# A change to a kernel

A Trainium2 kernel in raw Bass. Each change is traced through the code before it is run; then its result is given, and at the end why.

## The inputs

From the reference program:

~~~python
kernel_name = 'mk_conv_seq_d1_conv_nchw512_026e51'
_drawn_inputs = setup_inputs
def setup_inputs(seed: int = 0):
    np.random.seed(seed)
    _w = jnp.asarray
    def _rec_inputs():
        import jax
        import jax.numpy as jnp
        _gk = jax.random.key(seed)
        x = -0.000125 + 0.9999 * jax.random.normal(jax.random.fold_in(_gk, 1), (16, 512, 64, 64), jnp.float32)
        return x
    x = _rec_inputs()
    def _L0_conv_setup():
        import jax, jax.numpy as jnp
        import numpy as np
        B, C, H, W = (16, 512, 64, 64)
        CQ = C // 8
        NEG_INF = -1e+30
        key = jax.random.key(seed)
        ks = jax.random.split(key, 8)
        x = jax.random.normal(ks[0], (B, C, H, W), dtype=jnp.float32)
        Wq = jax.random.normal(ks[1], (CQ, C), dtype=jnp.float32) * 0.02
        bq = jnp.zeros((CQ,), dtype=jnp.float32)
        Wk = jax.random.normal(ks[2], (CQ, C), dtype=jnp.float32) * 0.02
        bk = jnp.zeros((CQ,), dtype=jnp.float32)
        Wv = jax.random.normal(ks[3], (C, C), dtype=jnp.float32) * 0.02
        bv = jnp.zeros((C,), dtype=jnp.float32)
        gamma = jnp.array([0.5], dtype=jnp.float32)
        return {'x': x, 'Wq': Wq, 'bq': bq, 'Wk': Wk, 'bk': bk, 'Wv': Wv, 'bv': bv, 'gamma': gamma}
    _L0_conv_all = _L0_conv_setup()
    _L0_conv_in = {k: v for k, v in _L0_conv_all.items() if k in ('Wq', 'bq', 'Wk', 'bk', 'Wv', 'bv', 'gamma', )}
    del _L0_conv_all
    return {
        "x": x,
        "L0_conv_Wq": _L0_conv_in["Wq"],
        "L0_conv_bq": _L0_conv_in["bq"],
        "L0_conv_Wk": _L0_conv_in["Wk"],
        "L0_conv_bk": _L0_conv_in["bk"],
        "L0_conv_Wv": _L0_conv_in["Wv"],
        "L0_conv_bv": _L0_conv_in["bv"],
        "L0_conv_gamma": _L0_conv_in["gamma"],
    }
def setup_inputs(seed=0):
    import zlib
    import numpy as np
    out = dict(_drawn_inputs(seed))
    spreads = {'L0_conv_bq': (0.0, 0.461), 'L0_conv_bk': (0.0, 0.8), 'L0_conv_bv': (0.0, 0.1)}
    factors = {}
    for name, (base, spread) in spreads.items():
        noise = np.random.default_rng([zlib.crc32(name.encode()), seed]).standard_normal(out[name].shape)
        drawn = base * np.exp(spread * noise) if base else spread * noise
        out[name] = jnp.asarray(drawn.astype(out[name].dtype))
    for name, factor in factors.items():
        out[name] = (out[name] * factor).astype(out[name].dtype)
    return out
~~~

## The kernel

This version passes the check below. Lines that stand in the diff are not repeated here, as marked.

~~~python
from contextlib import ExitStack
import concourse.bass as bass
from concourse import mybir
ALU = mybir.AluOpType
ACT = mybir.ActivationFunctionType
F32 = mybir.dt.float32
F32R = mybir.dt.float32r
F16 = mybir.dt.float16
I32 = mybir.dt.int32
AX_X = mybir.AxisListType.X
RMAX = bass.bass_isa.ReduceOp.max
P = 128
NEG_INF = -1e30
P_SCALE = 2.0 ** 12
V_EXP = 14
MANT = 1 << 23
def criss_cross(nc, x, wqk_t, bqk, wv_t, wv, bv, gamma, out):
    B, C, H, W = x.shape
    CH = C // P
    CQ = wqk_t.shape[1] // 2
    HALF = H // 2
    PIX = H * W
    assert CQ == 64 and H == W == 64 and C == CH * P and bqk.shape[0] == P
    UNITS = 8
    ROWS = HALF // UNITS
    SPLITS = HALF // 2
    GROUPS = HALF // 4
    SET = 8
    SETS = HALF // SET
    APPLY = [("row", 0)] + [("col", g) for g in range(SETS)] + [("row", g) for g in range(1, SETS)]
    TILES = SET * len(APPLY)
# ... lines 32 to 37 stand in the diff
    v_dram = nc.dram_tensor("v_dram", (H, PITCH, 2 * C), F16, kind="Internal").ap()
    with ExitStack() as ctx:
        def sb(name, shape, dt):
            return ctx.enter_context(nc.sbuf_tensor(name, shape, dt))
        def sem(name):
            return ctx.enter_context(nc.semaphore(name))
        xs = sb("xs", [P, CH, H, W], F32)
        wv_hi = sb("wv_hi", [P, CH, C], F32R)
# ... lines 46 to 52 stand in the diff
        pt = sb("pt", [P, 2, 2, SET, P], F16)
        ident = sb("ident", [P, P], F32)
        own = sb("own", [P, 64], F32)
        neg_inf = sb("neg_inf", [P, 1], F32)
        zero = sb("zero", [P, 1], F32)
        tick = sb("tick", [P, 2], F32)
        bqk_sb = sb("bqk_sb", [P, 1], F32)
        gamma_sb = sb("gamma_sb", [P, 1], F32)
        bv_sb = sb("bv_sb", [P, CH], F32)
        gbv = sb("gbv", [P, CH], F32)
        gsc = sb("gsc", [P, 1], F32)
        l1 = sb("l1", [P, CH], F32)
        l1p = sb("l1p", [P, 1], F32)
        l1_all = sb("l1_all", [P, 1], F32)
        amax_u = sb("amax_u", [P, UNITS], F32)
        amax_p = sb("amax_p", [P, 1], F32)
        amax_all = sb("amax_all", [P, 1], F32)
        bound = sb("bound", [P, 1], F32)
        expo = sb("expo", [P, 1], I32)
        v_mul = sb("v_mul", [P, 1], F32)
        v_inv = sb("v_inv", [P, 1], F32)
        out_mul = sb("out_mul", [P, 1], F32)
        m_row = sb("m_row", [P, HALF], F32)
        m_col = sb("m_col", [P, HALF], F32)
        t_row = sb("t_row", [P, HALF], F32)
        mj_row = sb("mj_row", [P, HALF], F32)
        mj_col = sb("mj_col", [P, HALF], F32)
        r_row = sb("r_row", [P, HALF], F32)
        r_col = sb("r_col", [P, HALF], F32)
        def shared(*tensors):
            made = []
            for name, shape, dt in tensors[:-1]:
                with nc.sbuf_tensor(name, shape, dt) as t:
# ... lines 86 to 93 stand in the diff
            pass
        with nc.sbuf_tensor("k_high", [P, PIX], F32R) as k_high, \
                nc.sbuf_tensor("k_low", [P, PIX], F32R) as k_low:
            pass
        v_high = sb("v_high", [P, HALF // 2, 2, C], F16)
# ... lines 99 to 105 stand in the diff
        ident_zero = sem("ident_zero")
        ident_made = sem("ident_made")
        own_step = sem("own_step")
        l1_step = sem("l1_step")
        x_loaded = [sem(f"x_loaded{i}") for i in range(UNITS)]
# ... lines 111 to 116 stand in the diff
        k_copied = sem("k_copied")
        q_turned = sem("q_turned")
        s_mm = sem("s_mm")
        s_out = sem("s_out")
        amax_step = sem("amax_step")
        amax_done = sem("amax_done")
        stat = sem("stat")
        scale_step = sem("scale_step")
        shifted = sem("shifted")
        exped = sem("exped")
        probs = sem("probs")
        v_mm = sem("v_mm")
        v_hi = sem("v_hi")
        v_lo = sem("v_lo")
        v_stored = sem("v_stored")
# ... lines 132 to 137 stand in the diff
        added = sem("added")
        def ap(base, dims):
            return bass.AP(base.tensor, base.offset, [base.ap[0], *[list(d) for d in dims]])
        def x_rows(r, n):
# ... lines 142 to 149 stand in the diff
            return ap(part[:, t:t + 1], [(HALF, 2), (1, 2), (W, H)])
        def unit_pairs(t, b, i):
            chans = t[b].rearrange("(c p) h w -> p c h w", p=P)
            rows = [slice(a * HALF + ROWS * i, a * HALF + ROWS * (i + 1)) for a in range(2)]
            return [(chans[:, :, r, :].rearrange("p c h w -> p c (h w)"),
                     xs[:, :, r, :].rearrange("p c h w -> p c (h w)")) for r in rows]
        def over_line(stats):
            return stats[:].unsqueeze(2).to_broadcast([P, HALF, 64])
        def transposed(g, a, k):
            pairs = ps[64 * k:64 * k + 64, PT_BANK + g % 2, :].rearrange("p (i n) -> p i n", n=P)
            return pairs[:, :, 64 * a:64 * a + 64]
# ... lines 161 to 171 stand in the diff
            def load(b, i):
                for src, dst in unit_pairs(x, b, i):
                    sp.dma_start(dst, src).then_inc(x_loaded[i], 16)
            sp.dma_start(wqk_sb[:], wqk_t.rearrange("(c p) n -> p c n", p=P)).then_inc(w_loaded, 16)
            sp.dma_start(bqk_sb[:], bqk).then_inc(w_loaded, 16)
            sp.dma_start(gamma_sb[:], gamma).then_inc(w_loaded, 16)
            sp.dma_start(bv_sb[:], bv).then_inc(w_loaded, 16)
            load(0, 0)
            sp.dma_start(wv_t_sb[:], wv_t.rearrange("(c p) n -> p c n", p=P)).then_inc(w_loaded, 16)
            sp.dma_start(wv_sb[:], wv.rearrange("(c p) n -> p c n", p=P)).then_inc(w_loaded, 16)
            for i in range(1, UNITS):
                load(0, i)
            def image(b, following):
                for i in range(UNITS):
                    for part, made in ((k_high, qk_hi), (k_low, qk_lo)):
                        sp.wait_ge(made, b * UNITS + i + 1)
                        sp.dma_start(unit_pixels(part[0:64], i).bitcast(F32),
                                     unit_pixels(part[64:128], i).bitcast(F32)).then_inc(k_copied, 16)
                for t in range(HALF):
                    sp.wait_ge(v_hi, b * HALF + t + 1)
                    sp.wait_ge(v_lo, b * HALF + t + 1)
                    for a in range(2):
                        sp.dma_start(v_dram[2 * t + a, 0:W, :],
                                     v_tile(t)[64 * a:64 * a + 64].rearrange("p s c -> p (s c)")
                                     ).then_inc(v_stored, 16)
                sp.wait_ge(v_stored, b * (HALF * 32) + HALF * 32)
                for n in range(HALF // 2):
                    if n >= RING:
                        sp.wait_ge(out_mm, b * TILES + COL_FROM + 2 * (n - RING) + 2)
                    for a in range(2):
                        sp.dma_start(
                            v_ring[64 * a:64 * a + 64, n % RING].rearrange("p t s c -> p (t s c)"),
                            v_dram[:, a * HALF + 2 * n:a * HALF + 2 * n + 2, :].rearrange("h t c -> h (t c)"),
                        ).then_inc(col_loaded[n % RING], 16)
                for i in range(UNITS + LAG):
                    if i < UNITS:
                        sp.wait_ge(added, b * TILES + max(COL_TO, HALF + ROWS * (i + 1)))
                        for dst, src in unit_pairs(out, b, i):
                            sp.dma_start(dst, src).then_inc(stored[i], 16)
                    if i >= LAG and following:
                        sp.wait_ge(stored[i - LAG], b * 32 + 32)
                        load(b + 1, i - LAG)
            with sp.Fori(0, B - 1) as b:
                image(b, True)
            image(B - 1, False)
            for i in range(UNITS):
                sp.wait_ge(stored[i], 32 * B)
        @block.tensor
        def _(pe):
            pe.wait_ge(w_split, 4)
            pe.wait_ge(consts, 3)
            pe.wait_ge(ident_made, 1)
            def products(dst, chunks):
                for c, (lh, ll, rh, rl) in enumerate(chunks):
                    pe.matmul(dst, lh, rh, start=(c == 0), stop=False)
                    pe.matmul(dst, lh, rl, start=False, stop=False)
                    last = pe.matmul(dst, ll, rh, start=False, stop=(c == CH - 1))
# ... lines 229 to 243 stand in the diff
                for n in range(2 * GROUPS):
                    if n >= 2:
                        pe.wait_ge(s_out, b * 2 * GROUPS + n - 1)
                    for k in range(4):
                        t = 4 * (n % GROUPS) + k
                        dst = ps[:, S_BANK + 2 * (n % 2) + k // 2, 256 * (k % 2):256 * (k % 2) + 256]
                        pair = t - k % 2
                        if n < GROUPS:
                            queries = q_parts[:, P * t:P * t + P]
                            keys = [part[:, P * pair:P * pair + 2 * P] for part in (k_high, k_low)]
                        else:
                            queries = q_cols[:, t]
                            keys = [col_keys(pair, part) for part in (k_high, k_low)]
# ... lines 257 to 275 stand in the diff
                                            src[:, t:t + 2, :].rearrange("p k u -> p (k u)"), ident[:])
                    last.then_inc(pt_mm, 1)
                pe.wait_ge(probs, b * 2 + 2)
                transposes(0)
                for g, (kind, n) in enumerate(APPLY):
                    if g + 1 < len(APPLY):
                        transposes(g + 1)
                    pe.wait_ge(pt_hi, b * len(APPLY) + g + 1)
                    pe.wait_ge(pt_lo, b * len(APPLY) + g + 1)
                    for k in range(SET):
                        t, i = SET * n + k, SET * g + k
                        if i >= 4:
                            pe.wait_ge(added, b * TILES + i - 3)
# ... lines 289 to 298 stand in the diff
                            else:
                                dst = ap(ps[:, OUT_BANK + i % 4, 64 * c:64 * c + 1], [(256, 2), (1, 64)])
                            v_high_part, v_low_part = (v[:, part, P * c:P * c + P] for part in range(2))
                            p_high, p_low = (pt[:, g % 2, part, k] for part in range(2))
                            pe.matmul(dst, v_high_part, p_high, start=True, stop=False)
                            pe.matmul(dst, v_high_part, p_low, start=False, stop=False)
                            last = pe.matmul(dst, v_low_part, p_high, start=False, stop=True)
                        last.then_inc(out_mm, 1)
        @block.scalar
        def _(act):
            act.wait_ge(w_loaded, 16 * 6)
            act.activation(wqk_hi[:], wqk_sb[:], ACT.Copy).then_inc(w_split, 1)
# ... lines 311 to 335 stand in the diff
                    tile_step, half_step = (P, 64) if n < GROUPS else (64, P)
                    for a in range(2):
                        src = ap(ps[64 * a:64 * a + 64, S_BANK + 2 * (n % 2), half_step * a:half_step * a + 1],
                                 [(512, 2), (256 + tile_step, 2), (1, 64)])
                        t = 4 * (n % GROUPS)
                        last = act.activation(
                            dst[64 * a:64 * a + 64, t:t + 4, :].rearrange("p (i k) u -> p i k u", i=2), src, ACT.Copy)
# ... lines 343 to 354 stand in the diff
                        s = (s_row, s_col)[n]
                        act.activation(s[:], s[:], ACT.Exp).then_inc(exped, 1)
                for g in range(len(APPLY)):
# ... lines 358 to 367 stand in the diff
            dve.memset(neg_inf[:], NEG_INF).then_inc(consts, 1)
            dve.wait_ge(w_loaded, 16 * 6)
            dve.wait_ge(w_split, 2)
            dve.tensor_tensor(wqk_lo[:], wqk_sb[:], wqk_hi[:].bitcast(F32), ALU.subtract).then_inc(w_split, 1)
            dve.tensor_tensor(wv_lo[:], wv_t_sb[:], wv_hi[:].bitcast(F32), ALU.subtract).then_inc(w_split, 1)
            dve.tensor_reduce(l1[:], wv_sb[:], AX_X, ALU.add, apply_absolute_value=True).then_inc(l1_step, 1)
            dve.wait_ge(l1_step, 1)
            dve.tensor_reduce(l1p[:], l1[:], AX_X, ALU.max).then_inc(l1_step, 1)
            dve.tensor_scalar(gbv[:], bv_sb[:], gamma_sb[:, 0:1], None, ALU.mult).then_inc(consts, 1)
            dve.tensor_scalar(gsc[:], gamma_sb[:], 1.0 / P_SCALE, None, ALU.mult).then_inc(l1_step, 1)
# ... lines 378 to 403 stand in the diff
                            out=unit_pixels(dst, i), in0=ps[lo:lo + 64, QK_BANK + i % 2, :],
# ... lines 405 to 412 stand in the diff
                dve.wait_ge(amax_step, b * (UNITS + 1) + UNITS)
                dve.tensor_reduce(amax_p[:], amax_u[:], AX_X, ALU.max).then_inc(amax_step, 1)
                dve.wait_ge(amax_done, b + 1)
                dve.tensor_scalar(bound[:], amax_all[:], l1_all[:, 0:1], 2.0 ** -90, ALU.mult,
                                  ALU.max).then_inc(scale_step, 1)
                dve.wait_ge(scale_step, b * 4 + 1)
                dve.tensor_scalar(expo[:], bound[:].bitcast(I32), 0x7F800000, None,
                                  ALU.bitwise_and).then_inc(scale_step, 1)
                dve.wait_ge(scale_step, b * 4 + 2)
                dve.tensor_scalar(v_inv[:].bitcast(I32), expo[:], float(-V_EXP * MANT), None, ALU.add)
                dve.tensor_scalar(v_mul[:].bitcast(I32), expo[:], -1.0, float((254 + V_EXP) * MANT), ALU.mult,
                                  ALU.add).then_inc(scale_step, 1)
# ... lines 425 to 435 stand in the diff
                        dve.wait_ge(s_out, b * 2 * GROUPS + 2 * GROUPS)
                        dve.tensor_reduce(m_row[:], s_row[:], AX_X, ALU.max).then_inc(stat, 1)
                        dve.copy_predicated(s_col[:], ap(own[:], [(0, HALF), (1, 64)]).bitcast(I32),
                                            ap(neg_inf[:], [(0, HALF), (0, 64)])).then_inc(stat, 1)
                        step(2)
                        dve.tensor_reduce(m_col[:], s_col[:], AX_X, ALU.max).then_inc(stat, 1)
                        step(3)
                        swap(t_row, m_col).then_inc(stat, 1)
                        step(4)
                        dve.tensor_tensor(mj_row[:], m_row[:], t_row[:], ALU.max).then_inc(stat, 1)
                        step(5)
                        swap(mj_col, mj_row).then_inc(stat, 1)
                        step(6)
                    if j in (1, 2):
                        s, m = ((s_row, mj_row), (s_col, mj_col))[j - 1]
                        dve.tensor_tensor(s[:], s[:], over_line(m), ALU.subtract).then_inc(shifted, 1)
                    if j == EXP_AT + 2:
                        dve.wait_ge(exped, b * 2 + 2)
                        dve.tensor_reduce(m_row[:], s_row[:], AX_X, ALU.add)
                        dve.tensor_reduce(m_col[:], s_col[:], AX_X, ALU.add).then_inc(stat, 1)
                        step(7)
                        swap(t_row, m_col).then_inc(stat, 1)
                        step(8)
                        dve.tensor_tensor(mj_row[:], m_row[:], t_row[:], ALU.add).then_inc(stat, 1)
                        step(9)
                        dve.reciprocal(r_row[:], mj_row[:]).then_inc(stat, 1)
                        step(10)
                        dve.tensor_scalar(mj_row[:], r_row[:], P_SCALE, None, ALU.mult).then_inc(stat, 1)
                        step(11)
                        swap(mj_col, mj_row).then_inc(stat, 1)
                        step(12)
# ... lines 467 to 498 stand in the diff
        def _(pool):
            pool.memset(ident[:], 0.0).then_inc(ident_zero, 1)
            pool.memset(zero[:], 0.0).then_inc(ident_zero, 1)
            pool.memset(own[:], 0.0).then_inc(ident_zero, 1)
            pool.wait_ge(ident_zero, 3)
            pool.affine_select(out=ident[:], in_=ident[:], compare_op=ALU.not_equal, fill=1.0, base=0,
                               pattern=[[-1, P]], channel_multiplier=1).then_inc(ident_made, 1)
            pool.wait_ge(ident_made, 1)
            for q in range(4):
                if q:
                    pool.wait_ge(own_step, q)
                part = own[32 * q:32 * q + 32, :]
                pool.affine_select(out=part, in_=part, compare_op=ALU.not_equal, fill=1.0, base=q % 2,
                                   pattern=[[-1, 64]], channel_multiplier=2).then_inc(own_step, 1)
# ... lines 513 to 524 stand in the diff
                                 [(P, ROWS), (HALF, 2), (1, HALF)]).bitcast(F32)
                        dst = ap(q_cols[:, 0, HALF * a + ROWS * i:HALF * a + ROWS * i + 1],
# ... lines 527 to 540 stand in the diff
    import concourse.bacc as bacc
    from concourse.bass_utils import run_bass_kernel_spmd
    nc = bacc.Bacc("TRN2", target_bir_lowering=False, num_devices=1)
    wq, wk, wv = (np.asarray(w) for w in (L0_conv_Wq, L0_conv_Wk, L0_conv_Wv))
    given = {
        "x": np.asarray(x),
        "wqk_t": np.concatenate([wq.T, wk.T], axis=1),
        "bqk": np.concatenate([np.asarray(L0_conv_bq), np.asarray(L0_conv_bk)]).reshape(-1, 1),
        "wv_t": wv.T,
        "wv": wv,
        "bv": np.asarray(L0_conv_bv).reshape(-1, 128).T,
        "gamma": np.broadcast_to(np.asarray(L0_conv_gamma).reshape(1, 1), (128, 1)),
    }
    arrays = {f"{name}_dram": np.ascontiguousarray(a) for name, a in given.items()}
    args = [nc.dram_tensor(name, a.shape, mybir.dt.from_np(a.dtype), kind="ExternalInput").ap()
            for name, a in arrays.items()]
    shape, dtype = _OUT
    args.append(nc.dram_tensor("out_dram", shape, mybir.dt.from_np(np.dtype(dtype)), kind="ExternalOutput").ap())
    criss_cross(nc, *args)
    return run_bass_kernel_spmd(nc, [arrays], core_ids=[0]).results[0]["out_dram"]
~~~

## The check

Each version is built for the chip and then run in the instruction-level simulator with its race detector on. The run must end, and the outputs must be finite and agree with the reference within bounds. A version can fail by a data race, a semaphore race, a deadlock, NaN or inf, wrong values, a read of memory that it has not written, or a refusal by the build. The simulator fills memory that was never written with NaN and refuses most reads of bytes that still belong to an earlier tile.

## Change 1, to the kernel above

~~~diff
--- before.py
+++ after.py
@@ -32,6 +32,10 @@
     COL_FROM, COL_TO = 8, 8 + HALF
     LAG = 2
     EXP_AT = 3
+    EARLY = 4
+    QK_SLOTS = 4
+    POOL_QK = (0, 4, 8, 12)
+    AHEAD = 3
     STATS = 12
     RING = 4
     PITCH = W + 2
@@ -46,7 +50,6 @@
         wv_lo = sb("wv_lo", [P, CH, C], F32R)
         wqk_hi = sb("wqk_hi", [P, CH, P], F32R)
         wqk_lo = sb("wqk_lo", [P, CH, P], F32R)
-        split_hi = sb("split_hi", [P, 2, 2, CH, P], F32R)
         split_lo = sb("split_lo", [P, 2, 2, CH, P], F32R)
         s_row = sb("s_row", [P, HALF, 64], F32)
         s_col = sb("s_col", [P, HALF, 64], F32)
@@ -86,8 +89,13 @@
                     made.append(t)
             name, shape, dt = tensors[-1]
             return made + [sb(name, shape, dt)]
+        split_hi, pt_whole = shared(("split_hi", [P, 2, 2, CH, P], F32R), ("pt_whole", [P, 2, SET, 64], F32))
         q_parts, v_ring = shared(("q_parts", [P, PIX], F32R), ("v_ring", [P, RING, 2, 2, C], F16))
-        q_cols, v_low = shared(("q_cols", [P, HALF, P], F32R), ("v_low", [P, HALF // 2, 2, C], F16))
+        with nc.sbuf_tensor("q_cols", [P, HALF, P], F32R) as q_cols, \
+                nc.sbuf_tensor("more_hi", [P, 2, 2, CH, P], F32R) as more_hi, \
+                nc.sbuf_tensor("more_lo", [P, 2, 2, CH, P], F32R) as more_lo:
+            pass
+        v_low = sb("v_low", [P, HALF // 2, 2, C], F16)
         with nc.sbuf_tensor("wv_t_sb", [P, CH, C], F32) as wv_t_sb, \
                 nc.sbuf_tensor("wv_sb", [P, CH, C], F32) as wv_sb, \
                 nc.sbuf_tensor("wqk_sb", [P, CH, P], F32) as wqk_sb:
@@ -99,7 +107,8 @@
         def v_tile(t):
             return v_low[:, t] if t < HALF // 2 else v_high[:, t - HALF // 2]
         ps = ctx.enter_context(nc.psum_tensor("ps", [P, 8, 512], F32))
-        S_BANK, OUT_BANK, V_BANK, QK_BANK, PT_BANK = 0, 0, 4, 6, 6
+        S_BANK, OUT_BANK, V_BANK, QK_BANK, PT_BANK = 0, 0, 4, 6, 4
+        V_BANKS = 4
         w_loaded = sem("w_loaded")
         w_split = sem("w_split")
         consts = sem("consts")
@@ -111,6 +120,7 @@
         stored = [sem(f"stored{i}") for i in range(UNITS)]
         hi_split = sem("hi_split")
         lo_split = sem("lo_split")
+        lo_split_pool = sem("lo_split_pool")
         qk_mm = sem("qk_mm")
         qk_hi = sem("qk_hi")
         qk_lo = sem("qk_lo")
@@ -132,6 +142,7 @@
         col_loaded = [sem(f"col_loaded{i}") for i in range(RING)]
         biased = sem("biased")
         pt_mm = sem("pt_mm")
+        pt_out = sem("pt_out")
         pt_hi = sem("pt_hi")
         pt_lo = sem("pt_lo")
         out_mm = sem("out_mm")
@@ -142,8 +153,12 @@
             return ap(xs[:, 0, r, :], [(HALF * W, 2 * CH), (1, n * W)])
         def x_tiles(j):
             return ap(xs[:, 0, 2 * j, :], [(W, 2), (HALF * W, 2 * CH), (1, W)])
-        def split_slot(part, s):
-            return part[:, s % 2].rearrange("p r c (a w) -> p r (c a) w", a=2)
+        def slot(part, s):
+            if s < SPLITS and s % QK_SLOTS >= 2:
+                return {"hi": more_hi, "lo": more_lo}[part][:, s % 2]
+            return {"hi": split_hi, "lo": split_lo}[part][:, s % 2]
+        def by_row(split):
+            return split.rearrange("p r c (a w) -> p r (c a) w", a=2)
         def unit_pixels(part, i):
             return part[:, ROWS * P * i:ROWS * P * (i + 1)]
         def col_keys(t, part):
@@ -161,11 +176,35 @@
         def placed(g, part, a, k):
             pairs = pt[64 * a:64 * a + 64, g % 2, part].rearrange("p (i k) n -> p i k n", k=2)
             return pairs[:, :, k, 64 * a:64 * a + 64]
+        def whole(g, a, k):
+            pairs = pt_whole[64 * a:64 * a + 64, g % 2].rearrange("p (i k) n -> p i k n", k=2)
+            return pairs[:, :, k]
+        def by_pool(s):
+            return s >= SPLITS or s in POOL_QK
+        DVE_SPLITS = sum(not by_pool(s) for s in range(2 * SPLITS))
+        def wait_lo_split(eng, b, s):
+            if by_pool(s):
+                n = sum(by_pool(r) for r in range(s + 1))
+                eng.wait_ge(lo_split_pool, b * (2 * SPLITS - DVE_SPLITS) + n)
+            else:
+                n = sum(not by_pool(r) for r in range(s + 1))
+                eng.wait_ge(lo_split, b * DVE_SPLITS + n)
+        def sums_and_place(kind, t, sums):
+            if kind == "row":
+                return sums.rearrange("p (c n) -> p c n", n=W), x_rows(t, 1)
+            return sums.rearrange("p (a n) -> p a n", a=2), ap(xs[:, 0, 0, t:t + 1], [(HALF, 2), (W, CH * H)])
+        def split_low(eng, b, s):
+            eng.wait_ge(hi_split, b * 2 * SPLITS + s + 1)
+            if s < SPLITS:
+                eng.wait_ge(x_loaded[s // 2], b * 32 + 32)
+            slot_free(eng, b, s)
+            eng.tensor_tensor(by_row(slot("lo", s)), x_tiles(s % SPLITS), by_row(slot("hi", s)).bitcast(F32),
+                              ALU.subtract).then_inc(lo_split_pool if by_pool(s) else lo_split, 1)
         def slot_free(eng, b, s):
             if s >= SPLITS + 2:
                 eng.wait_ge(v_mm, b * HALF + 2 * (s - SPLITS - 2) + 2)
-            elif s >= 2:
-                eng.wait_ge(qk_mm, b * SPLITS + s - 1)
+            elif s >= QK_SLOTS:
+                eng.wait_ge(qk_mm, b * SPLITS + s - QK_SLOTS + 1)
         block = ctx.enter_context(nc.Block())
         @block.sync
         def _(sp):
@@ -229,15 +268,28 @@
                 return last
             def split_ready(b, s):
                 pe.wait_ge(hi_split, b * 2 * SPLITS + s + 1)
-                pe.wait_ge(lo_split, b * 2 * SPLITS + s + 1)
+                wait_lo_split(pe, b, s)
+            def v_tiles(b, start, end):
+                for t in range(start, end):
+                    hi, lo = (slot(part, SPLITS + t // 2)[:, t % 2] for part in ("hi", "lo"))
+                    if t % 2 == 0:
+                        split_ready(b, SPLITS + t // 2)
+                    if t >= V_BANKS:
+                        pe.wait_ge(v_lo, b * HALF + t - V_BANKS + 1)
+                    elif t >= V_BANKS - 2:
+                        pe.wait_ge(qk_lo, b * UNITS + UNITS - (V_BANKS - 1 - t))
+                    last = products(ps[:, V_BANK + t % V_BANKS, :],
+                                    [(hi[:, c], lo[:, c], wv_hi[:, c], wv_lo[:, c]) for c in range(CH)])
+                    last.then_inc(v_mm, 1)
             with pe.Fori(0, B) as b:
                 for s in range(SPLITS):
                     if s % 2 == 0 and s >= 4:
                         pe.wait_ge(qk_lo, b * UNITS + s // 2 - 1)
                     split_ready(b, s)
                     dst = ps[:, QK_BANK + s // 2 % 2, 256 * (s % 2):256 * (s % 2) + 256]
-                    products(dst, [(wqk_hi[:, c], wqk_lo[:, c], split_hi[:, s % 2, :, c], split_lo[:, s % 2, :, c])
-                                   for c in range(CH)]).then_inc(qk_mm, 1)
+                    hi, lo = slot("hi", s), slot("lo", s)
+                    products(dst, [(wqk_hi[:, c], wqk_lo[:, c], hi[:, :, c], lo[:, :, c]) for c in range(CH)]).then_inc(qk_mm, 1)
+                v_tiles(b, 0, EARLY)
                 pe.wait_ge(qk_lo, b * UNITS + UNITS)
                 pe.wait_ge(k_copied, b * (32 * UNITS) + 32 * UNITS)
                 pe.wait_ge(q_turned, b * UNITS + UNITS)
@@ -257,19 +309,12 @@
                         pe.matmul(dst, queries, keys[0], start=True, stop=False)
                         last = pe.matmul(dst, queries, keys[1], start=False, stop=True)
                     last.then_inc(s_mm, 1)
-                for t in range(HALF):
-                    slot = t // 2 % 2
-                    if t % 2 == 0:
-                        split_ready(b, SPLITS + t // 2)
-                    if t >= 2:
-                        pe.wait_ge(v_lo, b * HALF + t - 1)
-                    last = products(ps[:, V_BANK + t % 2, :],
-                                    [(split_hi[:, slot, t % 2, c], split_lo[:, slot, t % 2, c], wv_hi[:, c],
-                                      wv_lo[:, c]) for c in range(CH)])
-                    last.then_inc(v_mm, 1)
+                v_tiles(b, EARLY, HALF)
                 def transposes(g):
                     kind, n = APPLY[g]
                     src = s_row if kind == "row" else s_col
+                    if g < 2:
+                        pe.wait_ge(v_lo, b * HALF + HALF - V_BANKS + g + 1)
                     for k in range(SET // 2):
                         t = SET * n + 2 * k
                         last = pe.transpose(ps[:, PT_BANK + g % 2, P * k:P * k + P],
@@ -289,10 +334,10 @@
                         if kind == "row":
                             v = v_tile(t)
                         else:
-                            turn, slot = divmod(t // 2, RING)
+                            turn, place = divmod(t // 2, RING)
                             if t % 2 == 0:
-                                pe.wait_ge(col_loaded[slot], b * (HALF // 2 // RING * 32) + (turn + 1) * 32)
-                            v = v_ring[:, slot, t % 2]
+                                pe.wait_ge(col_loaded[place], b * (HALF // 2 // RING * 32) + (turn + 1) * 32)
+                            v = v_ring[:, place, t % 2]
                         for c in range(CH):
                             if kind == "row":
                                 dst = ps[:, OUT_BANK + i % 4, P * c:P * c + P]
@@ -311,25 +356,27 @@
             act.activation(wv_hi[:], wv_t_sb[:], ACT.Copy).then_inc(w_split, 1)
             act.wait_ge(w_split, 4)
             act.wait_ge(l1_step, 1)
+            act.wait_ge(consts, 3)
             def split(b, s):
                 j = s % SPLITS
                 if s < SPLITS and j % 2 == 0:
                     act.wait_ge(x_loaded[j // 2], b * 32 + 32)
                 slot_free(act, b, s)
-                act.activation(split_slot(split_hi, s), x_tiles(j), ACT.Copy).then_inc(hi_split, 1)
+                act.activation(by_row(slot("hi", s)), x_tiles(j), ACT.Copy).then_inc(hi_split, 1)
             with act.Fori(0, B) as b:
-                split(b, 0)
+                for s in range(AHEAD):
+                    split(b, s)
                 for i in range(UNITS):
-                    split(b, 2 * i + 1)
-                    if i < UNITS - 1:
-                        split(b, 2 * i + 2)
+                    for s in (2 * i + AHEAD, 2 * i + AHEAD + 1):
+                        if s < SPLITS + 2:
+                            split(b, s)
                     act.wait_ge(qk_mm, b * SPLITS + 2 * i + 2)
                     for lo, part in ((0, q_parts), (64, k_high)):
                         last = act.activation(unit_pixels(part[lo:lo + 64], i), ps[lo:lo + 64, QK_BANK + i % 2, :],
                                               ACT.Identity, bias=bqk_sb[lo:lo + 64, :])
                     last.then_inc(qk_hi, 1)
-                split(b, SPLITS)
-                split(b, SPLITS + 1)
+                for j in range(2, EARLY):
+                    split(b, SPLITS + j)
                 for n in range(2 * GROUPS):
                     act.wait_ge(s_mm, b * 2 * GROUPS + n + 1)
                     dst = s_row if n < GROUPS else s_col
@@ -343,12 +390,18 @@
                     last.then_inc(s_out, 1)
                 act.wait_ge(scale_step, b * 4 + 3)
                 for j in range(SPLITS):
-                    if 1 <= j < SPLITS - 1:
-                        split(b, SPLITS + j + 1)
                     for t in (2 * j, 2 * j + 1):
                         act.wait_ge(v_mm, b * HALF + t + 1)
-                        act.activation(v_tile(t)[:, 0, :], ps[:, V_BANK + t % 2, :], ACT.Copy,
+                        act.activation(v_tile(t)[:, 0, :], ps[:, V_BANK + t % V_BANKS, :], ACT.Copy,
                                        scale=v_mul[:, 0:1]).then_inc(v_hi, 1)
+                    if EARLY <= j + 2 < SPLITS:
+                        split(b, SPLITS + j + 2)
+                    if j % 2 == 1:
+                        wait_lo_split(act, b, SPLITS + j)
+                        for c in range(CH):
+                            place = ap(xs[:, c, ROWS * (j // 2), :], [(HALF * W, 2), (1, ROWS * W)])
+                            last = act.activation(place, place, ACT.Identity, bias=gbv[:, c:c + 1])
+                        last.then_inc(biased, 1)
                     if j in (EXP_AT, EXP_AT + 1):
                         n = j - EXP_AT
                         act.wait_ge(shifted, b * 2 + n + 1)
@@ -358,10 +411,14 @@
                     act.wait_ge(pt_mm, b * len(APPLY) + g + 1)
                     if g >= 2:
                         act.wait_ge(out_mm, b * TILES + SET * (g - 1))
-                    for k in range(2):
-                        for a in range(2):
-                            last = act.activation(placed(g, 0, a, k), transposed(g, a, k), ACT.Copy)
-                    last.then_inc(pt_hi, 1)
+                        act.wait_ge(pt_lo, b * len(APPLY) + g - 1)
+                    for semaphore, dst in ((pt_hi, lambda a, k: placed(g, 0, a, k)),
+                                           (pt_out, lambda a, k: whole(g, a, k))):
+                        for k in range(2):
+                            for a in range(2):
+                                last = act.activation(dst(a, k), transposed(g, a, k), ACT.Copy)
+                        last.then_inc(semaphore, 1)
+                act.wait_ge(pt_lo, b * len(APPLY) + len(APPLY))
         @block.vector
         def _(dve):
             dve.memset(pt[:], 0.0).then_inc(consts, 1)
@@ -378,26 +435,21 @@
             dve.wait_ge(l1_step, 4)
             dve.wait_ge(own_step, 4)
             dve.wait_ge(consts, 3)
-            def split(b, s):
-                j = s % SPLITS
-                dve.wait_ge(hi_split, b * 2 * SPLITS + s + 1)
-                if s < SPLITS and j % 2 == 0:
-                    dve.wait_ge(x_loaded[j // 2], b * 32 + 32)
-                slot_free(dve, b, s)
-                dve.tensor_tensor(split_slot(split_lo, s), x_tiles(j), split_slot(split_hi, s).bitcast(F32),
-                                  ALU.subtract).then_inc(lo_split, 1)
             def swap(dst, src):
                 for q, r in ((0, 0), (1, 2), (2, 1), (3, 3)):
                     last = dve.transpose(dst[32 * r:32 * r + 32, :], src[32 * q:32 * q + 32, :])
                 return last
             with dve.Fori(0, B) as b:
+                def split_next(s):
+                    if s < SPLITS and not by_pool(s):
+                        split_low(dve, b, s)
                 def step(n):
                     dve.wait_ge(stat, b * STATS + n)
-                split(b, 0)
+                for s in range(AHEAD):
+                    split_next(s)
                 for i in range(UNITS):
-                    split(b, 2 * i + 1)
-                    if i < UNITS - 1:
-                        split(b, 2 * i + 2)
+                    split_next(2 * i + AHEAD)
+                    split_next(2 * i + AHEAD + 1)
                     dve.wait_ge(qk_hi, b * UNITS + i + 1)
                     for lo, dst, high in ((0, q_parts[64:128], q_parts[0:64]), (64, k_low[64:128], k_high[64:128])):
                         last = dve.scalar_tensor_tensor(
@@ -405,8 +457,6 @@
                             scalar=bqk_sb[lo:lo + 64, :], in1=unit_pixels(high, i).bitcast(F32),
                             op0=ALU.add, op1=ALU.subtract)
                     last.then_inc(qk_lo, 1)
-                split(b, SPLITS)
-                split(b, SPLITS + 1)
                 for i in range(UNITS):
                     dve.tensor_reduce(amax_u[:, i:i + 1], x_rows(ROWS * i, ROWS), mybir.AxisListType.XY, ALU.max,
                                       apply_absolute_value=True).then_inc(amax_step, 1)
@@ -425,11 +475,9 @@
                 dve.wait_ge(scale_step, b * 4 + 3)
                 dve.tensor_scalar(out_mul[:], v_inv[:], gsc[:, 0:1], None, ALU.mult).then_inc(scale_step, 1)
                 for j in range(SPLITS):
-                    if 1 <= j < SPLITS - 1:
-                        split(b, SPLITS + j + 1)
                     for t in (2 * j, 2 * j + 1):
                         dve.wait_ge(v_hi, b * HALF + t + 1)
-                        dve.scalar_tensor_tensor(out=v_tile(t)[:, 1, :], in0=ps[:, V_BANK + t % 2, :],
+                        dve.scalar_tensor_tensor(out=v_tile(t)[:, 1, :], in0=ps[:, V_BANK + t % V_BANKS, :],
                                                  scalar=v_mul[:, 0:1], in1=v_tile(t)[:, 0, :], op0=ALU.mult,
                                                  op1=ALU.subtract).then_inc(v_lo, 1)
                     if j == 0:
@@ -467,32 +515,16 @@
                     if j in (EXP_AT + 3, EXP_AT + 4):
                         s, r = ((s_row, mj_row), (s_col, mj_col))[j - EXP_AT - 3]
                         dve.tensor_tensor(s[:], s[:], over_line(r), ALU.mult).then_inc(probs, 1)
-                def low(g):
-                    dve.wait_ge(pt_hi, b * len(APPLY) + g + 1)
-                    if g >= 2:
-                        dve.wait_ge(out_mm, b * TILES + SET * (g - 1))
-                    for k in range(2):
-                        for a in range(2):
-                            last = dve.tensor_tensor(placed(g, 1, a, k), transposed(g, a, k), placed(g, 0, a, k),
-                                                     ALU.subtract)
-                    last.then_inc(pt_lo, 1)
-                dve.wait_ge(biased, b * SPLITS + SPLITS)
+                dve.wait_ge(biased, b * UNITS + UNITS)
                 dve.wait_ge(scale_step, b * 4 + 4)
-                low(0)
                 for g, (kind, n) in enumerate(APPLY):
-                    if g + 1 < len(APPLY):
-                        low(g + 1)
                     for k in range(SET):
                         t, i = SET * n + k, SET * g + k
                         if i in (COL_FROM, COL_TO):
                             dve.wait_ge(added, b * TILES + i)
                         dve.wait_ge(out_mm, b * TILES + i + 1)
                         bank = ps[:, OUT_BANK + i % 4, :]
-                        if kind == "row":
-                            sums, place = bank.rearrange("p (c n) -> p c n", n=64), x_rows(t, 1)
-                        else:
-                            sums = bank.rearrange("p (a n) -> p a n", a=2)
-                            place = ap(xs[:, 0, 0, t:t + 1], [(HALF, 2), (W, CH * H)])
+                        sums, place = sums_and_place(kind, t, bank)
                         dve.scalar_tensor_tensor(out=place, in0=sums, scalar=out_mul[:, 0:1], in1=place,
                                                  op0=ALU.mult, op1=ALU.add).then_inc(added, 1)
         @block.gpsimd
@@ -513,12 +545,18 @@
             pool.wait_ge(own_step, 4)
             pool.wait_ge(l1_step, 2)
             pool.partition_all_reduce(l1_all[:], l1p[:], P, RMAX).then_inc(l1_step, 1)
-            pool.wait_ge(consts, 3)
             def wait(semaphore, value, n):
                 pool.wait_ge(semaphore, value)
                 pool.tensor_tensor(tick[:, n:n + 1], zero[:], zero[:], ALU.add)
             with pool.Fori(0, B) as b:
+                def split_next(s):
+                    if by_pool(s) and s < SPLITS + 2:
+                        split_low(pool, b, s)
+                for s in range(AHEAD):
+                    split_next(s)
                 for i in range(UNITS):
+                    split_next(2 * i + AHEAD)
+                    split_next(2 * i + AHEAD + 1)
                     pool.wait_ge(qk_lo, b * UNITS + i + 1)
                     for a in range(2):
                         src = ap(q_parts[:, ROWS * P * i + W * a:ROWS * P * i + W * a + 1],
@@ -527,14 +565,20 @@
                                  [(1, ROWS), (64, 2), (P, HALF)])
                         last = pool.tensor_tensor(dst, src, ap(zero[:], [(0, ROWS), (0, 2), (0, HALF)]), ALU.add)
                     last.then_inc(q_turned, 1)
+                for j in range(2, EARLY):
+                    split_low(pool, b, SPLITS + j)
                 wait(amax_step, b * (UNITS + 1) + UNITS + 1, 0)
                 pool.partition_all_reduce(amax_all[:], amax_p[:], P, RMAX).then_inc(amax_done, 1)
-                for j in range(SPLITS):
-                    pool.wait_ge(hi_split, b * 2 * SPLITS + SPLITS + j + 1)
-                    pool.wait_ge(lo_split, b * 2 * SPLITS + SPLITS + j + 1)
-                    place = ap(xs[:, 0, 2 * j, :], [(PIX, CH), (HALF * W, 2), (1, 2 * W)])
-                    pool.tensor_tensor(place, place, ap(gbv[:], [(1, CH), (0, 2), (0, 2 * W)]),
-                                       ALU.add).then_inc(biased, 1)
+                for j in range(EARLY, SPLITS):
+                    split_low(pool, b, SPLITS + j)
+                for g in range(len(APPLY)):
+                    pool.wait_ge(pt_hi, b * len(APPLY) + g + 1)
+                    pool.wait_ge(pt_out, b * len(APPLY) + g + 1)
+                    for a in range(2):
+                        half = slice(64 * a, 64 * a + 64)
+                        high, low = (pt[half, g % 2, part, :, half] for part in range(2))
+                        last = pool.tensor_tensor(low, pt_whole[half, g % 2], high, ALU.subtract)
+                    last.then_inc(pt_lo, 1)
 _OUT = ((16, 512, 64, 64), "float32")
 def kernel(x, L0_conv_Wq, L0_conv_bq, L0_conv_Wk, L0_conv_bk, L0_conv_Wv, L0_conv_bv, L0_conv_gamma):
     import numpy as np
~~~

### Trace

1. The hunks in order.
 - Constants: `EARLY`, `QK_SLOTS`, `POOL_QK`, `AHEAD`.
 - `split_hi` leaves its own allocation and joins `pt_whole` in `shared(...)`. `q_cols`, `more_hi` and `more_lo` are laid under `v_low`.
 - `PT_BANK` goes 6→4 and `V_BANKS = 4`. New semaphores are `lo_split_pool` and `pt_out`.
 - `slot`, `by_row`, `whole`, `by_pool`, `wait_lo_split` and `split_low` are new. `slot_free` now uses four slots.
 - PE: `v_tiles` is split around the scores, and `transposes` gains a `v_lo` wait.
 - ACT: it splits three ahead, does the bias add, and writes `pt_whole`.
 - DVE: it does only some low splits and loses `low(g)`.
 - Pool: it does the other low splits and the low half of `pt`, and loses the bias add and one `consts` wait.

2. V banks. Does `v_tiles` overwrite live QK sums? Tile t=2 goes to bank 6 and waits `qk_lo` ≥ 8b+7, so unit 6, the last on bank 6, is drained. Tile t=3 goes to bank 7 and waits for 8b+8. Tile t=4 waits `v_lo` ≥ 32b+1 on bank 4, and t=31 waits for 32b+28. For t=0,1 banks 4 and 5 last held transposes; PE has already waited `pt_lo` for every group, and Pool raises that only after `pt_out`. Closed.

3. Transposes. Group 0 waits `v_lo` ≥ 32b+29, which is tile 28 on bank 4; group 1 waits for 32b+30, which is tile 29 on bank 5. Group 2 is issued in trip g=1, after trip 0 waited `pt_lo` for group 0, which follows its `pt_out`. Bank 4 is free then. Closed.

4. Low-split counts. `POOL_QK` holds four of 16 QK splits and all 16 V splits go to Pool, so `DVE_SPLITS` is 12 and Pool has 20 per image. For b=0, s=5: DVE handles 1,2,3,5, so n=4. For s=16: Pool handles 0,4,8,12,16, so n=5. DVE and Pool issue in increasing s: Pool reaches s=16 at i=6 (2·6+4) and s=17 at i=7, then 18, 19, then 20 to 31. Each count has one incrementing engine. Closed.

5. Bias add on ACT. At j=1 it waits for low split 17, so Pool has finished reading tiles 0 and 1 of the V pass, and ACT's own high splits of them came earlier. DVE's amax reads precede `scale_step` 3, which ACT waits on. The operands `place` and `gbv` are SBUF fp32, legal there, and `consts` ≥ 3 covers `gbv`. `biased` reaches 8b+8. Closed.

6. `more_hi`/`more_lo` under `v_low`. Sizes per partition: `q_cols` 32·128·4 = 16384 B, and each `more` 2·2·4·128·4 = 8192 B; the sum is 32768. `v_low` is 16·2·512·2 = 32768, so it fits exactly. Next-image split 2 writes `more_hi` after ACT's wait on `pt_lo` for all 8 groups. Group 7's ACT copy waited `out_mm` ≥ 64b+48, so groups 0 to 5 are done, and the last reader of `v_low` is row group 1 at g=5. Closed.

7. `split_hi` and `pt_whole`. `shared` opens each tensor but the last in a `with` that ends at once, then keeps only the last: `return made + [sb(name, shape, dt)]`. The bytes that stay reserved are those of the last tensor. `pt_whole` is [P, 2, 8, 64] F32 = 2·8·64·4 = 4096 B. `split_hi` is [P, 2, 2, 4, 128] F32R = 8192 B. The neighbouring calls do not have this shape: `q_parts` and `v_ring` are both 16384 B. What owns the upper 4096 B of `split_hi`, which is exactly `split_hi[:, 1]`? The next allocation is the following line, `q_parts`, beginning where `pt_whole` ends. So `split_hi[:, 1]` lies on the first 1024 columns of `q_parts`, units 0 and 1.

8. Does any wait keep those two apart? `slot` sends s=1,5,9,13 and the odd V splits to `split_hi[:, 1]`. ACT's order is: splits 0,1,2; at i=0 splits 3 and 4, wait `qk_mm` ≥ 2, write `q_parts[0:64]` unit 0, raise `qk_hi`; at i=1 split 5. Split 5 waits for `x_loaded[2]` and `slot_free`, `qk_mm` ≥ 5-4+1 = 2, and nothing about `qk_lo` or `q_turned`.

 On `qk_hi` ≥ 1, DVE reads `q_parts[0:64]` unit 0 as `in1` and writes `q_parts[64:128]` unit 0. ACT's split 5 writes the same bytes on all 128 partitions. DVE's trip-0 splits 3 and 4 come before its `qk_hi` wait and do not order these two. Pool also reads `q_parts` unit 0 for `q_turned` after `qk_lo` ≥ 1, likewise unordered with split 5. These are write/write and read/write pairs that nothing orders.

9. Could the first image be saved by timing? Even in the friendliest order, split 5 replaces `q_parts` units 0 and 1 by split x, and split 17 does so again at i=7. PE's row scores then read `q_parts[:, 0:128]` as queries, so values would be wrong too. The conflict does not depend on which engine gets there first.

10. The lower half. `pt_whole` lies on `split_hi[:, 0]`. ACT writes it after all V tiles have been consumed (its `v_mm` waits). Next-image split 0 follows `act.wait_ge(pt_lo, ... + len(APPLY))`, after Pool's last read. Closed.

11. Space. The large tensors are 65536 (xs), 16384 (wv), 4096 (wqk), 8192 (split_lo), 16384 (s), 8192 (pt), 4096, 16384, 32768 and 32768, plus about 1.8 KiB of small ones: about 202 KiB against the usable 208 KiB the Trainium skill's SBUF page gives. The build has room.

12. Forecast. Waits, banks and counts close, and no cycle of waits was found. What does not close is step 8: ACT's split 5 against DVE's and Pool's accesses to `q_parts` unit 0, in the first image, on bytes shared through the undersized last member of `shared`. Wrong values would follow, but the unordered accesses are met earlier, so the race detector should stop the run first.

Verdict before the run: it fails with a data race (chance of passing: 4 in 100).

### Result

The version failed with a data race.

~~~text
RaceCondition: Single-core race (core 0)
WRITE(split_hi) without proper synchronization with prior op WRITE(q_parts) which is Activation instruction #8, but this WRITE is only synchronized with Activation instructions through #4.
Prior Instruction I-2974 : ACT Activation wait:S[qk_mm]>=R[Activation_tmp_2971] out=[dt.float32r@q_parts_set:[[4096, 64], [1, 512]]] in=[dt.float32@ps_set+3072:[[4096, 64], [1, 512]], dt.float32@bqk_sb_set:[[1, 64], [1, 1]], 1, 0] func=ActivationFunctionType.Identity 
Current Instruction I-2977 : ACT Activation wait:S[qk_mm]>=R[Activation_tmp_2971] out=[dt.float32r@split_hi_set+1024:[[2048, 128], [1, 1024]]] in=[dt.float32@xs_set+640:[[16384, 128], [64, 2], [2048, 8], [1, 64]], 0, 1, 0] func=ActivationFunctionType.Copy  update:S[hi_split]++1
  Fil
~~~

## Trying a fix

Step 7 found this fault and step 8 named split 5, one half of the pair. The current write's `split_hi_set+1024` is `split_hi[:, 1]` and `xs_set+640` is row 10, so split 5. The prior I-2974, Activation #8, wrote `q_parts` unit 0. The larger tensor must stand last in `shared`.

~~~diff
--- before.py
+++ after.py
@@ -90,5 +90,5 @@
             name, shape, dt = tensors[-1]
             return made + [sb(name, shape, dt)]
-        split_hi, pt_whole = shared(("split_hi", [P, 2, 2, CH, P], F32R), ("pt_whole", [P, 2, SET, 64], F32))
+        pt_whole, split_hi = shared(("pt_whole", [P, 2, SET, 64], F32), ("split_hi", [P, 2, 2, CH, P], F32R))
         q_parts, v_ring = shared(("q_parts", [P, PIX], F32R), ("v_ring", [P, RING, 2, 2, C], F16))
         with nc.sbuf_tensor("q_cols", [P, HALF, P], F32R) as q_cols, \
~~~

The last member now reserves all 8192 B, so `q_parts` begins after `split_hi`, and `pt_whole` still shares only `split_hi[:, 0]`. The allocation grows by 4096 B, to about 206 KiB of 208 KiB, which is what the passing version needed. The other shared groups have equal sizes. A race or semaphore fault in the later phases, hidden by this early stop, is the remaining risk; the printed waits show none. Chance of passing: 86 in 100.

The patched version passed the check.

The pass confirms that reserving all 8192 B ends the overlap, and that the simulator finds no second fault behind it; the patched version was not run on a chip. It cures the fault by placement, adds no wait and gives up no part of the change. The cost is 4096 B more per partition than the failing version. The other printed groups are not all equal, as the text before the run had it: `wv_t_sb`, `wv_sb` and `wqk_sb` take 18432 B, while `v_high`, which ends their group, takes 32768 B. In each of them the last tensor is at least as large as what shares its bytes, so no other place needs mending.

## Why change 1 failed

The rule that decides the case comes from the code: `shared` keeps reserved only the bytes of its last member, so that member has to be the largest, unless the uses of the excess and of the tensor under it are kept apart. Before the change `split_hi` had its own `sb` allocation, and no tensor could lie on it.

On a chip (not run) the two ACT writes issue in order, but split 5 still replaces queries that PE reads later, and that DVE and Pool may not have read yet, so the output would be wrong.

The trace in hindsight. The forecast was right, and steps 7 and 8 decided it. The message names a nearer pair than step 8 did: ACT's own write of unit 0 against ACT's split 5, both on one queue.

Two details of step 8 are false; neither changes its conclusion. Split 5 does not itself wait for `x_loaded[2]`: `split` waits only where `j % 2 == 0`, so split 4 made that wait earlier on ACT, and split 5 waits only on `qk_mm`. DVE's trip 0 does low split 3 alone, because `POOL_QK` gives split 4 to Pool. Step 9 is loose about unit 1: ACT writes that unit after split 5, so it is later splits on `split_hi[:, 1]`, such as 9, 13 and 17, that replace it.

Step 11's total is rounded; the patched version needs 4 KiB more, and it builds. Its pass settles the doubts closed in steps 2 to 6 and 10 for the simulator only.

To carry over. When a change makes two tensors share one allocation through a helper that keeps only the last one reserved, compute both sizes in bytes and check that the last is at least as large as the other; otherwise the excess lies on the next tensor allocated, which is safe only where the uses of the two are kept apart.
